# A change to a kernel

A Trainium2 kernel in raw Bass. Each change is traced through the code before it is run; then its result is given, and at the end why.

## The inputs

From the reference program:

~~~python
kernel_name = 'mk_cond_resid_d4_seqx_r4_c98ce7'
~~~

The reference program's inputs, by name, type and shape:

~~~text
x: float32 [32, 64, 1024]
itok_B_0_15: int32 [32]
itok_B_0_2: int32 [32]
itok_B_0_7: int32 [32]
L0_cond_weights: float32 [16, 64, 64]
L1_cond_W: float32 [1024, 1024]
L1_cond_lora_A: float32 [16, 1024, 16]
L1_cond_lora_B: float32 [16, 16, 1024]
L2_cond_W: float32 [1024, 1024]
L2_cond_lora_A: float32 [5, 1024, 32]
L2_cond_lora_B_w: float32 [1024, 32]
L3_cond_W: float32 [1024, 1024]
L3_cond_Wr: float32 [8, 1024]
L3_cond_A: float32 [8, 16, 1024]
L3_cond_B: float32 [8, 1024, 16]
~~~

## The kernel

This version passes the check below. Parts that the changes do not touch are left out, as marked.

~~~python
from contextlib import ExitStack
import concourse.bass as bass
from concourse import mybir
F32 = mybir.dt.float32
F32R = mybir.dt.float32r
I32 = mybir.dt.int32
U32 = mybir.dt.uint32
ALU = mybir.AluOpType
ACT = mybir.ActivationFunctionType
P = 128
BANK = 512
LANG_BIAS = 5.0
SCALE2 = 16 / 32
SCALE3 = 32.0 / 16.0
def cond_resid_kernel(nc, x, idx_adapter, idx_labeler, idx_language, w0, w1, a1, w2, a2, b2, w3, b3, out):
    B, T, D = out.shape
    _, NA, _, R1 = a1.shape
    _, NL, _, R2 = a2.shape
    E = w3.shape[2] - D - b3.shape[0]
    R3 = b3.shape[0] // E
    K = D // P
    PER = P // T
    NB = B // PER
    assert PER == 2 and K == 8 and D == 2 * BANK and E * R3 == P and NB % 2 == 0
    ER = E * R3
    C3 = ER + E
# ... lines 27 to 32 left out
    LORA = NA * R1 // P
    ROWS = LORA + K
# ... lines 35 to 39 left out
    ACC_A = 3 * (K + 1)
    ACC_B = 3 * ROWS
    def f32(ap):
        return ap.bitcast(F32)
    def above(engine, semaphore, value):
        if not isinstance(value, int) or value > 0:
            engine.wait_ge(semaphore, value)
# ... lines 47 to 57 left out
    def at(name, shape, dtype, offset):
        return nc.alloc_sbuf_tensor_at(name, shape, dtype, offset=offset)
# ... lines 60 to 64 left out
    EY = [Y0, Y0 + 8 * K * WIDTH[0], Y0 + 8 * K * (WIDTH[0] + WIDTH[1])]
    W2S = pair("w2s", [P, K, D], X0)
    KH = K // 2
    HALF = 4 * KH * BANK
    MR = [at("mr_left", [P, K, BANK], F32, X0 + 2 * HALF), at("mr_right", [P, K, BANK], F32, X0)]
    TR = [at(f"tr{n + 1}", [P, KH, BANK], F32, X0 + (4 + n) * HALF) for n in range(4)]
    LOW = dict(b11=X0 + 2 * HALF, b21=X0 + 3 * HALF, b22=X0 + HALF, **{f"t{n + 1}": X0 + (4 + n) * HALF for n in range(4)})
    HIGH = dict(b11=EY[2], t1=EY[2] + HALF, t2=EY[0], b21=EY[0] + HALF, t3=EY[0] + 2 * HALF,
                b22=EY[1], t4=EY[1] + HALF)
# ... lines 74 to 83 left out
    TBA = at("tba", [P, K, A2C], F32, Z0)
    TBC = at("tbc", [P, K, C3], F32, Z0 + 4 * K * A2C)
    W1T = [pair("w1t0", [P, K, P], Z0 + 27136), pair("w1t1", [P, K, P], Z0 + 18944)]
    raw = [at(f"raw{n}", [P, K, P], F32, R0 + 4096 * n) for n in range(2)]
# ... lines 88 to 92 left out
    def small(name, shape, dtype=F32):
        size = 4
        for n in shape[1:]:
            size *= n
        t = at(name, shape, dtype, q[0])
        q[0] += -(-size // 32) * 32
        return t
    ident = small("ident", [P, P])
    idx_a = small("idx_a", [1, B], I32)
    idx_l = small("idx_l", [1, B], I32)
    lang = small("lang", [P, B], I32)
    langf = small("langf", [P, NB])
    iota = small("iota", [P, E])
    bias = small("bias", [P, NB, E])
    lg = small("lg", [P, E])
    top = small("top", [P, 8])
    topi = small("topi", [P, 8], U32)
    topf = small("topf", [P, 2])
    ex = small("ex", [P, 1])
    den = small("den", [P, 1])
    gw = small("gw", [P, 2])
    gm = small("gm", [P, 2, E])
    gate = small("gate", [P, E])
    late = q[0]
    b2stage = small("b2stage", [SEG2, BANK], F32R)
    assert q[0] <= 229344
    q[0] = late
    XN = (small("xn_hi", [P, SC], F32R), small("xn_lo", [P, SC], F32R))
    GHT = [(small(f"ght{s}_hi", [P, P], F32R), small(f"ght{s}_lo", [P, P], F32R)) for s in range(2)]
    h1c = small("h1c", [P, 2 * SEG1], F32R)
# ... lines 123 to 128 stand in the diff
    b3raw = at("b3raw", [P, D], F32, EY[1] + 2 * HALF + 4 * D)
    assert EY[1] + 2 * HALF + 8 * D <= EY[2] and EY[2] + 2 * HALF + 8 * K * SC <= Z0
    B1C = D + C3 + PER * R2
    after_a2 = Z0 + 4 * K * A2C
    DS = pair("ds", [P, KH, P], after_a2 + 4 * B1C)
    b2s = at("b2s", [SEG2, D + C3], F32R, after_a2 + 4 * B1C + 4096)
# ... lines 135 to 137 left out
    tmp = small("tmp", [P, KH, P])
    h1T = [small(f"h1T{s}", [2 * SEG1, P], F32R) for s in range(2)]
    assert q[0] <= Z0 + 27136
    h2T = [at(f"h2T{s}", [SEG2, P], F32R, R0 + 11264 + 512 * s) for s in range(2)]
    XA = W1T[0]
    XB = pair("xb", [P, K, P], X0)
    ost = [at(f"ost{n}", [P, BANK], F32, a) for n, a in enumerate((after_a2 + 4 * B1C, after_a2 + 4 * B1C + 2048,
# ... lines 145 to 150 stand in the diff
    with ExitStack() as ctx:
        bank = [ctx.enter_context(nc.psum_tensor(f"bank{n}", [P, BANK], F32)) for n in range(8)]
        def sem(name):
            return ctx.enter_context(nc.semaphore(name))
        b1scr = nc.dram_tensor("b1scr", (NA, 3, R1, XC), F32).ap()
        b2scr = nc.dram_tensor("b2scr", (SEG2, D + C3), F32).ap()
# ... lines 157 to 163 left out
        s_raw = [sem(f"s_raw{n}") for n in range(2)]
        s_id = sem("s_id")
        s_cst = sem("s_cst")
# ... lines 167 to 179 left out
        s_acc = sem("s_acc")
        s_acch = sem("s_acch")
        s_accl = sem("s_accl")
        s_b2st = sem("s_b2st")
# ... lines 184 to 188 left out
        s_b2s = sem("s_b2s")
        s_b3 = sem("s_b3")
        s_b3h = sem("s_b3h")
        s_b3l = sem("s_b3l")
        s_bd = sem("s_bd")
        s_bdc = sem("s_bdc")
        s_s0h = sem("s_s0h")
        s_s0l = sem("s_s0l")
# ... lines 197 to 202 stand in the diff
        s_oph = sem("s_oph")
        s_opl = sem("s_opl")
        s_sel = sem("s_sel")
        s_a1c = sem("s_a1c")
        s_z = sem("s_z")
# ... lines 208 to 210 left out
        s_wide = sem("s_wide")
        s_cp = sem("s_cp")
        s_add = sem("s_add")
        s_xmh = sem("s_xmh")
        s_xml = sem("s_xml")
        s_small = sem("s_small")
# ... lines 217 to 223 left out
        s_dc = sem("s_dc")
        s_top = sem("s_top")
        s_ex = sem("s_ex")
        s_gh = sem("s_gh")
        s_mix = sem("s_mix")
        s_y = sem("s_y")
        s_ya = sem("s_ya")
        s_yd = sem("s_yd")
        s_st = [sem(f"s_st{n}") for n in range(4)]
        NP = NB // 2
        LAST = ROWS - 1 - LORA
# ... lines 235 to 248 stand in the diff
            if c == 0:
                places.append((F3C, WIDTH[0], b1scr_rows[:, :, :, D + A2COL[0]:XC]))
            return places
        TILES = ((0, 0), (0, 1), (1, 1), (1, 0))
        BA, BB, BC, BD_, YB, RT = 0, 1, 2, 3, 4, 6
        Z1, Z2 = slice(SC, SC + P), slice(SC + P, SC + 2 * P)
# ... lines 255 to 271 left out
        def _(sp):
# ... lines 273 to 300 left out
            def store_lora(r):
                dst = b1scr[r * P // R1:(r + 1) * P // R1]
# ... lines 303 to 382 left out
        def _(pool):
# ... lines 384 to 388 left out
            def add_identities(items):
                for kind, n in items:
# ... lines 391 to 400 left out
                    nc.gpsimd.tensor_tensor(blk, blk, ident[:, :], ALU.add).then_inc(s_diag, 1)
            def store_b2(m):
                c = ORDER[m]
                pool.wait_ge(s_accl, (K + 1) * (m + 1))
                pool.dma_start(b2scr[:, COLUMN[c]:COLUMN[c] + WIDTH_A[c]], f32(b2stage[:, 0:WIDTH_A[c]])).then_inc(s_b2st, 16)
# ... lines 406 to 413 left out
            def diagonal(b, s, free):
                pool.wait_ge(s_w0[s], 16 * b + 32 - 16 * s)
                nc.gpsimd.tensor_tensor(bdraw[s][:, :], bdraw[s][:, :], ident[:, :], ALU.add).then_inc(s_bdc, 1)
                there, spare = held(pool, 2 * b + 1), held(pool, free)
                pool.wait_ge(s_id, 2)
                above(pool, s_mix, spare)
                pool.wait_ge(s_bdc, there)
# ... lines 421 to 431 stand in the diff
                for at_, n, src in chosen:
                    nc.gpsimd.tensor_copy(S[0][:, :, at_:at_ + n], src).then_inc(s_a1c, 1)
                pool.wait_ge(s_id, 2)
                pool.wait_ge(s_a1c, there)
                for at_, n, src in chosen:
                    nc.gpsimd.tensor_tensor(S[1][:, :, at_:at_ + n], src, f32(S[0][:, :, at_:at_ + n]), ALU.subtract).then_inc(s_sel, 1)
            def combine(out_, a, b, op):
                return nc.gpsimd.tensor_tensor(out_, a, b, op).then_inc(s_tr, 1)
            def right_of(n, k):
                b12, b21, b22 = MR[1][:, k, :], MR[0][:, KH + k, :], MR[1][:, KH + k, :]
                if n == 2:
                    pool.wait_ge(s_tr, formed(1, k))
                    combine(TR[1][:, k, :], b22, TR[0][:, k, :], ALU.subtract)
                elif n == 3:
                    combine(TR[2][:, k, :], b22, b12, ALU.subtract)
                else:
                    pool.wait_ge(s_tr, formed(2, k))
                    combine(TR[3][:, k, :], b21, TR[1][:, k, :], ALU.subtract)
            def row_there(k):
                pool.wait_ge(s_ra, 4 * k + 4)
# ... lines 452 to 458 stand in the diff
                row_there(k)
                if k < KH:
                    combine(TR[0][:, k, :], MR[1][:, k, :], MR[0][:, k, :], ALU.subtract)
                else:
                    for n in (3, 2, 4):
                        right_of(n, k - KH)
# ... lines 465 to 503 stand in the diff
        @block.scalar
        def _(act):
            def g_hi(n):
# ... lines 507 to 513 left out
                nc.scalar.activation(G[c][0][:, k, :], graw[c][:, k, :], ACT.Copy).then_inc(s_g3h, 1)
            def w1_hi(r, u):
                if not (isinstance(r, int) and r == 0):
                    act.wait_ge(s_acc, ACC_A + 3 * (r - 1))
                if isinstance(r, int) and r < LORA:
                    act.wait_ge(s_raw[u], 16)
                else:
                    act.wait_ge(s_diag1, r - LORA + 1)
                nc.scalar.activation(W1T[u][0][:, :, :], raw[u][:, :, :], ACT.Copy).then_inc(s_w1h, 1)
# ... lines 523 to 536 left out
            for m, c in enumerate(ORDER):
                w = WIDTH_A[c]
                for ob in range(K + 1):
                    for g in BETWEEN.get((m, ob), ()):
                        g_hi(g)
                    if m == 2 and ob in (1, 2):
                        part = A2PART[ob - 1]
# ... lines 544 to 563 left out
            def rows_raw(r, u, chunks=(1, 2)):
                row = bass.ds(r - LORA, 1)
# ... lines 566 to 583 left out
            def split_hi(name, ks):
                nc.scalar.activation(MO[name][0][:, ks, :], RAWOF[name][:, ks, :], ACT.Copy).then_inc(s_mh, 1)
            def operand_hi(dst, src):
                nc.scalar.activation(dst, src, ACT.Copy).then_inc(s_oph, 1)
            def left_hi(p):
                act.wait_ge(s_raw[0], 16 * p + 16 * (ROWS // 2 + 1))
                above(act, s_add, 3 * p)
                operand_hi(XA[0][:, :, :], raw[0][:, :, :])
            def xn_hi(b, to):
                act.wait_ge(s_nar, b + 1)
                above(act, s_small, 3 * b - 2)
                nc.scalar.activation(XN[0][:, :], bank[to][:, 0:SC], ACT.Copy).then_inc(s_xnh, 1)
            def h1_t(b, s):
                act.wait_ge(s_th, 2 * b + 1)
                nc.scalar.activation(h1T[s][:, :], bank[RT + s][0:2 * SEG1, Z1], ACT.Copy).then_inc(s_hts, 1)
            def h2_t(b, s):
                act.wait_ge(s_th, 2 * b + 2)
                nc.scalar.activation(h2T[s][:, :], bank[RT + s][0:SEG2, Z2], ACT.Copy).then_inc(s_hts, 1)
            def ght_hi(b, s):
                act.wait_ge(s_tg, b + 1)
                nc.scalar.activation(GHT[s][0][:, :], bank[RT + s][:, Z1], ACT.Copy).then_inc(s_ghh, 1)
            def exp_of(b):
                act.wait_ge(s_top, b + 1)
# ... lines 607 to 659 stand in the diff
                h2_t(b1, 1)
                if not last:
                    left_hi(p + 1)
                act.wait_ge(s_wide, made + PRODUCT["p3"])
                xm_hi(1, bank[BD_])
                exp_of(b1)
# ... lines 666 to 701 stand in the diff
        @block.vector
        def _(dve):
            V = nc.vector
            def lo(dst, src, hi, signal):
                V.tensor_tensor(dst, src, f32(hi), ALU.subtract).then_inc(signal, 1)
# ... lines 707 to 713 left out
            V.memset(ex[:, :], 0.0).then_inc(s_tab, 1)
# ... lines 715 to 721 left out
            V.memset(f32(B2X[1][:, :, R2:2 * R2]), 0.0).then_inc(s_b2l, 1)
            n = 0
            for m, c in enumerate(ORDER):
                w = WIDTH_A[c]
                for ob in range(K + 1):
                    for g in BETWEEN.get((m, ob), ()):
                        g_lo(g)
                    if m == 2 and ob in (1, 2):
                        part = A2PART[ob - 1]
# ... lines 731 to 753 left out
            def rows_raw(r, u):
                row = bass.ds(r - LORA, 1)
                w = D - 2 * F3C
                dve.wait_ge(s_id, 2)
                dve.wait_ge(s_acc, 3 * r + (ACC_A + 1))
                for dst, lo_, n in ((TBC[:, row, :], w, C3), (TBA[:, row, 0:3 * R2], w + C3, 3 * R2), (MR[1][:, row, 2 * F3C - BANK:BANK], 0, w)):
                    V.tensor_copy(dst.rearrange("p a n -> p (a n)"), stage_bank(u, 0)[:, lo_:lo_ + n]).then_inc(s_rd, 1)
# ... lines 761 to 787 left out
            def split_lo(name, ks, hi_count):
                dve.wait_ge(s_mh, hi_count)
                lo(MO[name][1][:, ks, :], RAWOF[name][:, ks, :], MO[name][0][:, ks, :], s_ml)
            def operand_lo(dst, src, hi, count):
                dve.wait_ge(s_oph, count)
                lo(dst, src, hi, s_opl)
            def left_lo(p):
                operand_lo(XA[1][:, :, :], raw[0][:, :, :], XA[0][:, :, :], OPS * p + 1)
            def xn_lo(b, to):
                dve.wait_ge(s_xnh, b + 1)
                lo(XN[1][:, :], bank[to][:, 0:SC], XN[0][:, :], s_xnl)
            def xm_lo(slot, src, count):
                dve.wait_ge(s_xmh, count)
                lo(XM[slot][1], src[:, :], XM[slot][0], s_xml)
            def ght_lo(b, s):
                dve.wait_ge(s_ghh, b + 1)
                lo(GHT[s][1][:, :], bank[RT + s][:, Z1], GHT[s][0][:, :], s_ghl)
            STEPS = 13
            NARROW_STEPS = 2
            class Steps:
                def __init__(self, b, at_):
                    self.b, self.n = b, at_
                def then(self, ins):
                    ins.then_inc(s_dc, 1)
                    self.n += 1
                def hold(self):
                    dve.wait_ge(s_dc, self.n)
            def first_low_rank(b, s, steps):
# ... lines 816 to 825 left out
            def second_low_rank(b, s, steps):
# ... lines 827 to 837 left out
            def route(b, s, steps):
# ... lines 839 to 844 left out
                V.max(top[:, :], lg[:, :]).then_inc(s_top, 1)
# ... lines 846 to 850 left out
            def gates(b, s, steps):
# ... lines 852 to 857 left out
                steps.then(V.tensor_tensor(gw[:, 1:2], gw[:, 0:1], ex[:, :], ALU.mult))
                steps.hold()
                for m in range(2):
                    steps.then(V.tensor_scalar(gm[:, m, :], iota[:, :], topf[:, m:m + 1], gw[:, m:m + 1], ALU.is_equal, ALU.mult))
                steps.hold()
                steps.then(V.tensor_tensor(gate[:, :], gm[:, 0, :], gm[:, 1, :], ALU.add))
# ... lines 864 to 913 stand in the diff
                xm_lo(1, bank[BD_], 4 * p + 2)
                gates(b1, 1, steps)
# ... lines 916 to 948 stand in the diff
            def product(to, ob, c, ks):
                w = WIDTH_A[c]
                for k in ks:
# ... lines 952 to 981 left out
            def rows(r, u):
                for j, c in enumerate(ORDER):
                    if j == 0:
                        pe.wait_ge(s_w1l, r + 1)
                    if isinstance(r, int) and r == 0:
                        pe.wait_ge(s_accl, ACC_A - 2 + j)
                    elif isinstance(r, int) and LORA <= r < 2 + LORA:
                        pe.wait_ge(s_accl, ACC_A + 3 * (r - 2) + j + 1)
                    elif not isinstance(r, int):
                        if j == 0:
                            pe.wait_ge(s_rd, 3 * r + (3 - 3 * (2 + LORA)))
                        else:
                            pe.wait_ge(s_ra, 4 * r + (2 * j - 4 * (2 + LORA)))
# ... lines 995 to 998 left out
                    ins.then_inc(s_acc, 1)
            pe.wait_ge(s_a2l, 2)
            for r in range(2 + LORA):
                rows(r, r % 2)
            with pe.Fori(1 + LORA // 2, ROWS // 2) as i:
                rows(2 * i, 0)
# ... lines 1005 to 1010 stand in the diff
                        ins = nc.tensor.matmul(bank[to][:, 0:SC], left[a][:, k, :], S[z][:, k, :], start=(k == 0 and (a, z) == TERMS[0]),
                                               stop=(k == K - 1 and (a, z) == TERMS[-1]), skip_group_check=True)
                ins.then_inc(s_nar, 1)
            LEFT = dict(p1=(XA, 0), p5=(CS, 0), p6=(DS, 0), p2=(XA, KH), p7=(CS, 0), p3=(XB, 0), p4=(XB, KH))
            RIGHT = dict(p1="b11", p5="t1", p6="t2", p2="b21", p7="t3", p3="b22", p4="t4")
            TO = dict(p1=BA, p5=BC, p6=BB, p2=BA, p7=BB, p3=BD_, p4=BB)
            OPENS = ("p1", "p5", "p6")
            def part(name, lo_, hi_):
# ... lines 1019 to 1023 left out
                if hi_ == 3 * KH:
                    ins.then_inc(s_wide, 1)
            def mixed(b, s):
                pe.wait_ge(s_bd, b + 1)
                pe.wait_ge(s_xnl, b + 1)
                for a, z in TERMS:
                    ins = nc.tensor.matmul(bank[RT + s][:, 0:SC], BD[s][a][:, :], XN[z][:, :], start=(a, z) == TERMS[0],
                                           stop=(a, z) == TERMS[-1], skip_group_check=True)
                ins.then_inc(s_small, 1)
            def h1_across(b, s):
                pe.wait_ge(s_h1c, 2 * b + 2)
                nc.tensor.matmul(bank[RT + s][0:2 * SEG1, Z1], f32(h1c[:, :]), ident[:, :], is_transpose=True, start=False, stop=True,
                                 skip_group_check=True).then_inc(s_th, 1)
            def h1_into(b, s, p):
                pe.wait_ge(s_hts, 2 * b + 1)
                pe.wait_ge(s_b1s[s], 64 * p + 64)
                nc.tensor.matmul(bank[RT + s][:, 0:C3 + PER * R2], h1T[s][:, :], b1s[s][:, D:], start=False, stop=True,
                                 skip_group_check=True).then_inc(s_small, 1)
            def h2_across(b, s):
                pe.wait_ge(s_h2c, 2 * b + 2)
                nc.tensor.matmul(bank[RT + s][0:SEG2, Z2], f32(h2c[:, :, :]).rearrange("p m r -> p (m r)"), ident[:, :], is_transpose=True,
                                 start=False, stop=True, skip_group_check=True).then_inc(s_th, 1)
            def h2_into(b, s):
                pe.wait_ge(s_hts, 2 * b + 2)
                nc.tensor.matmul(bank[RT + s][:, 0:C3], h2T[s][:, :], b2s[:, D:D + C3], start=False, stop=True,
                                 skip_group_check=True).then_inc(s_small, 1)
            def gated_across(b, s):
                pe.wait_ge(s_gh, b + 1)
                nc.tensor.transpose(bank[RT + s][:, Z1], gh[:, :, :].rearrange("p e r -> p (e r)"), ident[:, :]).then_inc(s_tg, 1)
            def tile(p, n, first, last):
# ... lines 1054 to 1061 left out
                ins.then_inc(s_mix, 1)
                nc.tensor.matmul(to[:, :], h1T[s][:, :], b1s[s][:, cols], start=False, stop=False, skip_group_check=True)
                nc.tensor.matmul(to[:, :], h2T[s][:, :], b2s[:, cols], start=False, stop=False, skip_group_check=True)
                pe.wait_ge(s_ghl, 2 * p + s + 1)
                if first and n == 0:
                    pe.wait_ge(s_b3l, 1)
# ... lines 1068 to 1139 stand in the diff
_OUTS = [((32, 64, 1024), "float32")]
def lay_out(x, itok_B_0_15, itok_B_0_2, itok_B_0_7, L0_cond_weights, L1_cond_W, L1_cond_lora_A, L1_cond_lora_B,
            L2_cond_W, L2_cond_lora_A, L2_cond_lora_B_w, L3_cond_W, L3_cond_Wr, L3_cond_A, L3_cond_B):
    import numpy as _np
# ... lines 1144 to 1147 left out
    D = x.shape[2]
# ... lines 1149 to 1178 left out
~~~

## The check

Each version is built for the chip and then run in the instruction-level simulator with its race detector on. The run must end, and the outputs must be finite and agree with the reference within bounds. A version can fail by a data race, a semaphore race, a deadlock, NaN or inf, wrong values, a read of memory that it has not written, or a refusal by the build. The simulator fills memory that was never written with NaN and refuses most reads of bytes that still belong to an earlier tile.

## Change 1, to the kernel above

~~~diff
--- before.py
+++ after.py
@@ -123,6 +123,7 @@
     gh = at("gh", [P, E, R3], F32, q[0])
     h2c = small("h2c", [P, 4, R2], F32R)
     assert q[0] <= 229344
+    print("LEFT", 229344 - q[0])
     S = pair("s", [P, K, SC], EY[2] + 2 * HALF)
     CS = pair("cs", [P, KH, P], EY[0] + 3 * HALF)
     B3 = pair("b3", [P, D], EY[1] + 2 * HALF)
@@ -145,6 +146,7 @@
                                                                  X0 + 2048, X0 + 6144))]
     def wide(t):
         return t.rearrange("p k n -> p (k n)")
+    sum0 = at("sum0", [P, KH, P], F32, after_a2 + 4 * B1C + 2048)
     held_p1 = at("held_p1", [P, BANK], F32, Z0 + 27136)
     held_p5 = at("held_p5", [P, BANK], F32, Z0 + 27136 + 4096)
     XM = [[wide(CS[z][:, :, :]) for z in range(2)], [wide(XB[z][:, 0:KH, :]) for z in range(2)]]
@@ -197,6 +199,7 @@
         s_ra = sem("s_ra")
         s_rd = sem("s_rd")
         s_tr = sem("s_tr")
+        s_trd = sem("s_trd")
         s_mh = sem("s_mh")
         s_ml = sem("s_ml")
         s_sum = sem("s_sum")
@@ -235,14 +238,14 @@
         OPS = 6
         PRODUCTS = 7
         PRODUCT = {n: i + 1 for i, n in enumerate(("p1", "p5", "p6", "p2", "p7", "p3", "p4"))}
-        SPLIT_HI = {n: i + 1 for i, n in enumerate(("b11", "t1", "t2a", "b21a", "t3a", "t2b", "b21b", "t3b", "b22", "t4"))}
-        SPLIT_LO = {n: i + 1 for i, n in enumerate(("b11", "t1a", "t2a", "b21a", "t1b", "t2b", "b21b", "t3a", "t3b", "b22", "t4"))}
+        SPLIT_HI = {n: i + 1 for i, n in enumerate(("b11", "t1", "t2a", "b21a", "t2b", "b21b", "t3a", "t3b", "b22", "t4"))}
+        SPLIT_LO = {n: i + 1 for i, n in enumerate(("b11", "t1a", "t2a", "t1b", "t2b", "b21a", "b21b", "t3a", "t3b", "b22", "t4"))}
+        BACK_SUM = {n: i + 1 for i, n in enumerate(("t2", "t4", "t3"))}
         FRONT, BACK, WHOLE = slice(0, KH - 1), slice(KH - 1, KH), slice(0, KH)
         def formed(combination, k):
             if combination == 1:
                 return k + 1
-            n = KH + 3 * k
-            return n + (dict(t3=1, t2=2, t4=3) if k < KH - 1 else dict(t2=1, t4=2, t3=3))[f"t{combination}"]
+            return KH + 3 * k + dict(t3=1, t2=2, t4=3)[f"t{combination}"]
         def in_place(b1scr_rows, c):
             runs = [(0, WIDTH[2])] if c == 2 else [(0, F3C)]
             places = [(lo, hi, b1scr_rows[:, :, :, COLUMN[c] + lo:COLUMN[c] + hi]) for lo, hi in runs]
@@ -421,11 +424,12 @@
                 nc.gpsimd.tensor_copy(BD[s][0][:, :], bdraw[s][:, :]).then_inc(s_bdc, 1)
                 pool.wait_ge(s_bdc, 2 * b + 2)
                 nc.gpsimd.tensor_tensor(BD[s][1][:, :], bdraw[s][:, :], f32(BD[s][0][:, :]), ALU.subtract).then_inc(s_bd, 1)
-            def select(b):
+            def choose(b):
                 a = [pool.value_load(idx_a[0:1, bass.ds(PER * b + h, 1)], min_val=0, max_val=NA - 1) for h in range(PER)]
                 l = [pool.value_load(idx_l[0:1, bass.ds(PER * b + h, 1)], min_val=0, max_val=NL - 1) for h in range(PER)]
-                chosen = [(C3 + h * R2, R2, TBA[:, :, bass.ds(l[h] * R2, R2)]) for h in range(PER)] \
+                return [(C3 + h * R2, R2, TBA[:, :, bass.ds(l[h] * R2, R2)]) for h in range(PER)] \
                     + [(C3 + PER * R2 + h * R1, R1, a1raw[:, bass.ds(a[h], 1), :, :].rearrange("p a k r -> p (a k) r")) for h in range(PER)]
+            def take(b, chosen):
                 free, there = held(pool, b), held(pool, 4 * b + 4)
                 pool.wait_ge(s_id, 2)
                 above(pool, s_nar, free)
@@ -452,7 +456,7 @@
                 pool.wait_ge(s_rd, 3 * k + 3)
             def first_sum(p):
                 pool.wait_ge(s_raw[1], 16 * p + 16 * (ROWS // 2 + 1))
-                above(pool, s_opl, OPS * p)
+                pool.wait_ge(s_opl, OPS * p)
                 nc.gpsimd.tensor_tensor(tmp[:, :, :], raw[1][:, 0:KH, :], raw[1][:, KH:K, :], ALU.add).then_inc(s_sum, 1)
             pool.wait_ge(s_b1st, 16 * 12 * LORA)
             for k in range(K - 1):
@@ -465,39 +469,45 @@
             pool.wait_ge(s_idx, 48)
             pool.wait_ge(s_bdz, 2)
             pool.wait_ge(s_a1, 16)
+            r11, r12, r21, r22 = [raw[n // 2][:, n % 2 * KH:(n % 2 + 1) * KH, :] for n in range(4)]
+            pool.wait_ge(s_raw[1], 16 * (ROWS // 2 + 1))
+            nc.gpsimd.tensor_tensor(sum0[:, :, :], r21, r22, ALU.add).then_inc(s_sum, 1)
             diagonal(0, 0, 0)
             diagonal(1, 1, 0)
+            chosen = choose(0)
             pool.wait_ge(s_acc, ACC_A + ACC_B - 2)
             pool.wait_ge(s_rd, 3 * LAST + 2)
             pool.wait_ge(s_ra, 4 * LAST + 2)
-            select(0)
-            row_there(LAST)
-            right_of(2, KH - 1)
+            take(0, chosen)
+            pool.wait_ge(s_raw[0], 16 * (ROWS // 2 + 1))
+            pool.wait_ge(s_opl, 2)
+            nc.gpsimd.tensor_tensor(sum0[:, :, :], sum0[:, :, :], r11, ALU.subtract).then_inc(s_sum, 1)
             pool.wait_ge(s_acc, ACC_A + ACC_B)
-            first_sum(0)
-            right_of(4, KH - 1)
+            pool.wait_ge(s_sum, 2)
+            nc.gpsimd.tensor_tensor(tmp[:, :, :], r12, sum0[:, :, :], ALU.subtract).then_inc(s_sum, 1)
             nc.gpsimd.memset(f32(b1s[0][:, D + C3:]), 0.0).then_inc(s_b1z, 1)
             pool.wait_ge(s_s0l, 1)
             nc.gpsimd.memset(f32(b1s[1][:, D + C3:]), 0.0).then_inc(s_b1z, 1)
-            right_of(3, KH - 1)
+            take(1, choose(1))
+            pool.wait_ge(s_opl, 4)
+            nc.gpsimd.tensor_tensor(r21, r11, r21, ALU.subtract).then_inc(s_sum, 1)
+            def next_blocks(p):
+                take(2 * p + 2, choose(2 * p + 2))
+                first_sum(p + 1)
+                take(2 * p + 3, choose(2 * p + 3))
+                diagonal(2 * p + 2, 0, 4 * p + 2)
+                diagonal(2 * p + 3, 1, 4 * p + 4)
+            next_blocks(0)
             def pair_sums(p, last):
-                r11, r12, r21 = raw[0][:, 0:KH, :], raw[0][:, KH:K, :], raw[1][:, 0:KH, :]
                 pool.wait_ge(s_raw[0], 16 * p + 16 * (ROWS // 2 + 1))
                 pool.wait_ge(s_opl, OPS * p + 2)
                 nc.gpsimd.tensor_tensor(tmp[:, :, :], tmp[:, :, :], r11, ALU.subtract).then_inc(s_sum, 1)
-                if isinstance(p, int) and p == 0:
-                    select(1)
                 pool.wait_ge(s_opl, OPS * p + 3)
                 nc.gpsimd.tensor_tensor(tmp[:, :, :], r12, tmp[:, :, :], ALU.subtract).then_inc(s_sum, 1)
                 pool.wait_ge(s_opl, OPS * p + 4)
                 nc.gpsimd.tensor_tensor(r21, r11, r21, ALU.subtract).then_inc(s_sum, 1)
                 if not last:
-                    select(2 * p + 2)
-                    first_sum(p + 1)
-                    select(2 * p + 3)
-                    diagonal(2 * p + 2, 0, 4 * p + 2)
-                    diagonal(2 * p + 3, 1, 4 * p + 4)
-            pair_sums(0, False)
+                    next_blocks(p)
             with pool.Fori(1, NP - 1) as p:
                 pair_sums(p, False)
             pair_sums(NP - 1, True)
@@ -607,53 +617,103 @@
                 nc.scalar.activation(ex[:, :], top[:, 0:1], ACT.Exp, bias=top[:, 1:2], scale=-1.0).then_inc(s_ex, 1)
             def xm_hi(slot, src):
                 nc.scalar.activation(XM[slot][0], src[:, :], ACT.Copy).then_inc(s_xmh, 1)
+            def held_back(p, name, dst, src):
+                act.wait_ge(s_wide, PRODUCTS * p + PRODUCT[name])
+                nc.scalar.activation(dst[:, :], src[:, :], ACT.Copy).then_inc(s_cp, 1)
+            def last_tiles_hi(p):
+                act.wait_ge(s_add, 3 * p + 3)
+                act.wait_ge(s_mix, 4 * p + 1)
+                xm_hi(0, bank[BC])
+                act.wait_ge(s_y, 4 * p + 1)
+                nc.scalar.activation(ost[0][:, :], bank[YB][:, :], ACT.Copy).then_inc(s_ya, 1)
+                act.wait_ge(s_wide, PRODUCTS * p + PRODUCT["p4"])
+                act.wait_ge(s_mix, 4 * p + 2)
+                xm_hi(1, bank[BB])
+                act.wait_ge(s_y, 4 * p + 3)
+                nc.scalar.activation(ost[2][:, :], bank[YB][:, :], ACT.Copy).then_inc(s_ya, 1)
+            def first_pair_hi():
+                act.wait_ge(s_acc, ACC_A + ACC_B - 2)
+                act.wait_ge(s_ra, 4 * KH)
+                act.wait_ge(s_rd, 3 * KH)
+                split_hi("b11", WHOLE)
+                act.wait_ge(s_tr, formed(1, KH - 1))
+                split_hi("t1", WHOLE)
+                rows_raw(ROWS - 1, 1, [1])
+                act.wait_ge(s_sum, 1)
+                operand_hi(CS[0][:, :, :], sum0[:, :, :])
+                act.wait_ge(s_rd, 3 * LAST + 1)
+                nc.scalar.activation(S[0][:, :, 0:C3], TBC[:, :, :], ACT.Copy).then_inc(s_s0h, 1)
+                act.wait_ge(s_tr, formed(2, KH - 2))
+                split_hi("t2", FRONT)
+                rows_raw(ROWS - 1, 1, [2])
+                act.wait_ge(s_ra, 4 * LAST)
+                split_hi("b21", FRONT)
+                act.wait_ge(s_trd, BACK_SUM["t2"])
+                split_hi("t2", BACK)
+                act.wait_ge(s_ra, 4 * LAST + 4)
+                split_hi("b21", BACK)
+                split_hi("t3", FRONT)
+                act.wait_ge(s_trd, BACK_SUM["t3"])
+                split_hi("t3", BACK)
+                act.wait_ge(s_sum, 2)
+                operand_hi(DS[0][:, :, :], sum0[:, :, :])
+                act.wait_ge(s_raw[1], 16 * (ROWS // 2 + 1))
+                operand_hi(XB[0][:, :, :], raw[1][:, :, :])
+                act.wait_ge(s_b2st, 16 * 3)
+                xn_hi(0, YB)
+                held_back(0, "p1", held_p1, bank[BA])
+                held_back(0, "p5", held_p5, bank[BC])
+                h1_t(0, 0)
+                act.wait_ge(s_rd, 3 * LAST + 3)
+                split_hi("b22", WHOLE)
+                h2_t(0, 0)
+                act.wait_ge(s_sum, 4)
+                operand_hi(CS[0][:, :, :], r21)
+                xn_hi(1, YB)
+                operand_hi(XB[0][:, 0:KH, :], tmp[:, :, :])
+                act.wait_ge(s_trd, BACK_SUM["t4"])
+                split_hi("t4", WHOLE)
+                h1_t(1, 1)
+                exp_of(0)
+                act.wait_ge(s_wide, PRODUCT["p7"])
+                xm_hi(0, bank[BA])
+                act.wait_ge(s_b3, 16)
+                nc.scalar.activation(B3[0][:, :], b3raw[:, :], ACT.Copy).then_inc(s_b3h, 1)
+                h2_t(1, 1)
+                left_hi(1)
+                act.wait_ge(s_wide, PRODUCT["p3"])
+                xm_hi(1, bank[BD_])
+                ght_hi(0, 0)
+                exp_of(1)
+                xn_hi(2, YB + 1)
+                ght_hi(1, 1)
+                last_tiles_hi(0)
             def pair_hi(p, last):
                 b0, b1 = 2 * p, 2 * p + 1
-                first = isinstance(p, int) and p == 0
                 made = PRODUCTS * p
                 act.wait_ge(s_sum, 4 * p + 1)
-                if not first:
-                    act.wait_ge(s_mix, 4 * p - 1)
+                act.wait_ge(s_mix, 4 * p - 1)
                 operand_hi(CS[0][:, :, :], tmp[:, :, :])
-                if first:
-                    act.wait_ge(s_tr, formed(2, KH - 1))
-                    split_hi("t2", BACK)
-                    split_hi("b21", BACK)
+                h1_t(b0, 0)
                 act.wait_ge(s_sum, 4 * p + 2)
-                if not first:
-                    act.wait_ge(s_st[0], 16 * p)
-                    act.wait_ge(s_st[1], 16 * p)
+                act.wait_ge(s_st[0], 16 * p)
+                act.wait_ge(s_st[1], 16 * p)
                 operand_hi(DS[0][:, :, :], tmp[:, :, :])
-                h1_t(b0, 0)
-                act.wait_ge(s_wide, made + PRODUCT["p1"])
-                nc.scalar.activation(held_p1[:, :], bank[BA][:, :], ACT.Copy).then_inc(s_cp, 1)
+                held_back(p, "p1", held_p1, bank[BA])
                 act.wait_ge(s_raw[1], 16 * p + 16 * (ROWS // 2 + 1))
-                if first:
-                    act.wait_ge(s_tr, formed(3, KH - 1))
-                else:
-                    act.wait_ge(s_mix, 4 * p)
-                    act.wait_ge(s_st[2], 16 * p)
-                    act.wait_ge(s_st[3], 16 * p)
+                act.wait_ge(s_mix, 4 * p)
+                act.wait_ge(s_st[2], 16 * p)
+                act.wait_ge(s_st[3], 16 * p)
                 operand_hi(XB[0][:, :, :], raw[1][:, :, :])
-                if first:
-                    split_hi("t3", BACK)
                 h2_t(b0, 0)
-                act.wait_ge(s_wide, made + PRODUCT["p5"])
-                nc.scalar.activation(held_p5[:, :], bank[BC][:, :], ACT.Copy).then_inc(s_cp, 1)
+                held_back(p, "p5", held_p5, bank[BC])
                 act.wait_ge(s_sum, 4 * p + 4)
-                operand_hi(CS[0][:, :, :], raw[1][:, 0:KH, :])
-                if first:
-                    split_hi("b22", WHOLE)
+                operand_hi(CS[0][:, :, :], r21)
                 exp_of(b0)
                 xn_hi(b1, YB)
                 act.wait_ge(s_sum, 4 * p + 3)
                 operand_hi(XB[0][:, 0:KH, :], tmp[:, :, :])
-                if first:
-                    split_hi("t4", WHOLE)
                 ght_hi(b0, 0)
-                if first:
-                    act.wait_ge(s_b3, 16)
-                    nc.scalar.activation(B3[0][:, :], b3raw[:, :], ACT.Copy).then_inc(s_b3h, 1)
                 h1_t(b1, 1)
                 act.wait_ge(s_wide, made + PRODUCT["p7"])
                 xm_hi(0, bank[BA])
@@ -666,36 +726,11 @@
                 if not last:
                     xn_hi(b0 + 2, YB + 1)
                 ght_hi(b1, 1)
-                act.wait_ge(s_add, 3 * p + 3)
-                act.wait_ge(s_mix, 4 * p + 1)
-                xm_hi(0, bank[BC])
-                act.wait_ge(s_y, 4 * p + 1)
-                nc.scalar.activation(ost[0][:, :], bank[YB][:, :], ACT.Copy).then_inc(s_ya, 1)
-                act.wait_ge(s_wide, made + PRODUCT["p4"])
-                act.wait_ge(s_mix, 4 * p + 2)
-                xm_hi(1, bank[BB])
-                act.wait_ge(s_y, 4 * p + 3)
-                nc.scalar.activation(ost[2][:, :], bank[YB][:, :], ACT.Copy).then_inc(s_ya, 1)
-            act.wait_ge(s_acc, ACC_A + ACC_B - 2)
-            act.wait_ge(s_ra, 4 * KH)
-            act.wait_ge(s_rd, 3 * KH)
-            split_hi("b11", WHOLE)
-            act.wait_ge(s_tr, formed(1, KH - 1))
-            split_hi("t1", WHOLE)
-            act.wait_ge(s_rd, 3 * LAST + 1)
-            nc.scalar.activation(S[0][:, :, 0:C3], TBC[:, :, :], ACT.Copy).then_inc(s_s0h, 1)
-            rows_raw(ROWS - 1, 1, [1])
+                last_tiles_hi(p)
+            r21 = raw[1][:, 0:KH, :]
+            act.wait_ge(s_acc, ACC_A + ACC_B - 3)
             left_hi(0)
-            act.wait_ge(s_tr, formed(2, KH - 2))
-            split_hi("t2", FRONT)
-            act.wait_ge(s_ra, 4 * LAST)
-            act.wait_ge(s_rd, 3 * LAST)
-            split_hi("b21", FRONT)
-            split_hi("t3", FRONT)
-            rows_raw(ROWS - 1, 1, [2])
-            act.wait_ge(s_b2st, 16 * 3)
-            xn_hi(0, YB)
-            pair_hi(0, False)
+            first_pair_hi()
             with act.Fori(1, NP - 1) as p:
                 pair_hi(p, False)
             pair_hi(NP - 1, True)
@@ -864,50 +899,105 @@
                 steps.hold()
                 V.tensor_tensor(gh[:, :, :], nar[:, 0:ER].rearrange("p (e r) -> p e r", e=E),
                                 gate[:, :].unsqueeze(2).to_broadcast([P, E, R3]), ALU.mult).then_inc(s_gh, 1)
-            def pair_lo(p, last):
-                b0, b1 = 2 * p, 2 * p + 1
-                first = isinstance(p, int) and p == 0
-                made, ops = PRODUCTS * p, OPS * p
-                steps = Steps(p, 2 * STEPS * p)
-                operand_lo(CS[1][:, :, :], tmp[:, :, :], CS[0][:, :, :], ops + 2)
-                if first:
-                    dve.wait_ge(s_tr, formed(4, KH - 1))
-                    split_lo("t2", BACK, SPLIT_HI["t2b"])
-                first_low_rank(b0, 0, steps)
-                operand_lo(DS[1][:, :, :], tmp[:, :, :], DS[0][:, :, :], ops + 3)
-                if first:
-                    split_lo("b21", BACK, SPLIT_HI["b21b"])
-                second_low_rank(b0, 0, steps)
-                operand_lo(XB[1][:, :, :], raw[1][:, :, :], XB[0][:, :, :], ops + 4)
-                if first:
-                    dve.wait_ge(s_tr, formed(3, KH - 1))
-                    split_lo("t3", FRONT, SPLIT_HI["t3a"])
-                route(b0, 0, steps)
-                operand_lo(CS[1][:, :, :], raw[1][:, 0:KH, :], CS[0][:, :, :], ops + 5)
-                dve.wait_ge(s_wide, made + PRODUCT["p6"])
+            def sum_p1(p):
+                dve.wait_ge(s_wide, PRODUCTS * p + PRODUCT["p6"])
                 dve.wait_ge(s_cp, 2 * p + 1)
                 V.tensor_tensor(bank[BB][:, :], bank[BB][:, :], held_p1[:, :], ALU.add).then_inc(s_add, 1)
-                if first:
-                    split_lo("t3", BACK, SPLIT_HI["t3b"])
+            def sum_p5(p):
                 dve.wait_ge(s_add, 3 * p + 1)
                 dve.wait_ge(s_cp, 2 * p + 2)
                 V.tensor_tensor(bank[BD_][:, :], bank[BB][:, :], held_p5[:, :], ALU.add).then_inc(s_add, 1)
+            def sum_p7(p):
+                dve.wait_ge(s_wide, PRODUCTS * p + PRODUCT["p7"])
+                V.tensor_tensor(bank[BC][:, :], bank[BB][:, :], held_p5[:, :], ALU.add).then_inc(s_add, 1)
+            def last_tiles_lo(p):
+                xm_lo(0, bank[BC], 4 * p + 3)
+                xm_lo(1, bank[BB], 4 * p + 4)
+                for n in (1, 3):
+                    dve.wait_ge(s_y, 4 * p + n + 1)
+                    V.tensor_copy(ost[n][:, :], bank[YB + 1][:, :]).then_inc(s_yd, 1)
+            def back_sum(n, a, b):
+                row = slice(KH - 1, KH)
+                V.tensor_tensor(TR[n - 1][:, row, :], a, b, ALU.subtract).then_inc(s_trd, 1)
+            def first_pair_lo(steps):
+                left_lo(0)
+                rows_raw(ROWS - 1, 1)
+                dve.wait_ge(s_tr, formed(1, KH - 1))
+                split_lo("b11", WHOLE, SPLIT_HI["b11"])
+                dve.wait_ge(s_tr, formed(2, KH - 2))
+                split_lo("t1", FRONT, SPLIT_HI["t1"])
+                operand_lo(CS[1][:, :, :], sum0[:, :, :], CS[0][:, :, :], 2)
+                dve.wait_ge(s_s0h, 1)
+                lo(S[1][:, :, 0:C3], TBC[:, :, :], S[0][:, :, 0:C3], s_s0l)
+                dve.wait_ge(s_tr, formed(4, KH - 2))
+                split_lo("t2", FRONT, SPLIT_HI["t2a"])
+                b12, b22, b21 = MR[1][:, KH - 1:KH, :], MR[1][:, K - 1:K, :], MR[0][:, K - 1:K, :]
+                dve.wait_ge(s_ra, 4 * LAST + 4)
+                dve.wait_ge(s_rd, 3 * LAST + 3)
+                back_sum(2, b22, TR[0][:, BACK, :])
+                dve.wait_ge(s_trd, BACK_SUM["t2"])
+                split_lo("t1", BACK, SPLIT_HI["t1"])
+                back_sum(4, b21, TR[1][:, BACK, :])
+                back_sum(3, b22, b12)
+                dve.wait_ge(s_trd, BACK_SUM["t4"])
+                split_lo("t2", BACK, SPLIT_HI["t2b"])
+                split_lo("b21", FRONT, SPLIT_HI["b21a"])
+                dve.wait_ge(s_sum, 3)
+                operand_lo(DS[1][:, :, :], sum0[:, :, :], DS[0][:, :, :], 3)
+                split_lo("b21", BACK, SPLIT_HI["b21b"])
+                operand_lo(XB[1][:, :, :], raw[1][:, :, :], XB[0][:, :, :], 4)
+                dve.wait_ge(s_b2st, 16 * 3)
+                V.memset(f32(h1c[:, :]), 0.0).then_inc(s_z, 1)
+                xn_lo(0, YB)
+                dve.wait_ge(s_z, 1)
+                dve.wait_ge(s_cst, E + 4)
+                first_low_rank(0, 0, steps)
+                split_lo("t3", FRONT, SPLIT_HI["t3a"])
+                second_low_rank(0, 0, steps)
+                sum_p1(0)
+                split_lo("t3", BACK, SPLIT_HI["t3b"])
+                sum_p5(0)
+                operand_lo(CS[1][:, :, :], r21, CS[0][:, :, :], 5)
+                split_lo("b22", WHOLE, SPLIT_HI["b22"])
+                xn_lo(1, YB)
+                operand_lo(XB[1][:, 0:KH, :], tmp[:, :, :], XB[0][:, 0:KH, :], 6)
+                first_low_rank(1, 1, steps)
+                split_lo("t4", WHOLE, SPLIT_HI["t4"])
+                route(0, 0, steps)
+                sum_p7(0)
+                gates(0, 0, steps)
+                second_low_rank(1, 1, steps)
+                xm_lo(0, bank[BA], 1)
+                dve.wait_ge(s_b3h, 1)
+                lo(B3[1][:, :], b3raw[:, :], B3[0][:, :], s_b3l)
+                left_lo(1)
+                xm_lo(1, bank[BD_], 2)
+                ght_lo(0, 0)
+                route(1, 1, steps)
+                gates(1, 1, steps)
+                xn_lo(2, YB + 1)
+                ght_lo(1, 1)
+                last_tiles_lo(0)
+            def pair_lo(p, last, steps):
+                b0, b1 = 2 * p, 2 * p + 1
+                ops = OPS * p
+                operand_lo(CS[1][:, :, :], tmp[:, :, :], CS[0][:, :, :], ops + 2)
+                first_low_rank(b0, 0, steps)
+                operand_lo(DS[1][:, :, :], tmp[:, :, :], DS[0][:, :, :], ops + 3)
+                second_low_rank(b0, 0, steps)
+                operand_lo(XB[1][:, :, :], raw[1][:, :, :], XB[0][:, :, :], ops + 4)
+                route(b0, 0, steps)
+                operand_lo(CS[1][:, :, :], r21, CS[0][:, :, :], ops + 5)
                 gates(b0, 0, steps)
-                if first:
-                    split_lo("b22", WHOLE, SPLIT_HI["b22"])
+                sum_p1(p)
+                sum_p5(p)
                 xn_lo(b1, YB)
                 operand_lo(XB[1][:, 0:KH, :], tmp[:, :, :], XB[0][:, 0:KH, :], ops + 6)
                 first_low_rank(b1, 1, steps)
                 ght_lo(b0, 0)
-                if first:
-                    split_lo("t4", WHOLE, SPLIT_HI["t4"])
                 second_low_rank(b1, 1, steps)
-                dve.wait_ge(s_wide, made + PRODUCT["p7"])
-                V.tensor_tensor(bank[BC][:, :], bank[BB][:, :], held_p5[:, :], ALU.add).then_inc(s_add, 1)
+                sum_p7(p)
                 xm_lo(0, bank[BA], 4 * p + 1)
-                if first:
-                    dve.wait_ge(s_b3h, 1)
-                    lo(B3[1][:, :], b3raw[:, :], B3[0][:, :], s_b3l)
                 route(b1, 1, steps)
                 if not last:
                     left_lo(p + 1)
@@ -916,33 +1006,12 @@
                 if not last:
                     xn_lo(b0 + 2, YB + 1)
                 ght_lo(b1, 1)
-                xm_lo(0, bank[BC], 4 * p + 3)
-                xm_lo(1, bank[BB], 4 * p + 4)
-                for n in (1, 3):
-                    dve.wait_ge(s_y, 4 * p + n + 1)
-                    V.tensor_copy(ost[n][:, :], bank[YB + 1][:, :]).then_inc(s_yd, 1)
-            rows_raw(ROWS - 1, 1)
-            dve.wait_ge(s_tr, formed(1, KH - 1))
-            split_lo("b11", WHOLE, SPLIT_HI["b11"])
-            dve.wait_ge(s_tr, formed(2, KH - 2))
-            split_lo("t1", FRONT, SPLIT_HI["t1"])
-            dve.wait_ge(s_s0h, 1)
-            lo(S[1][:, :, 0:C3], TBC[:, :, :], S[0][:, :, 0:C3], s_s0l)
-            left_lo(0)
-            dve.wait_ge(s_tr, formed(4, KH - 2))
-            split_lo("t2", FRONT, SPLIT_HI["t2a"])
-            split_lo("b21", FRONT, SPLIT_HI["b21a"])
-            dve.wait_ge(s_b2st, 16 * 3)
-            V.memset(f32(h1c[:, :]), 0.0).then_inc(s_z, 1)
-            dve.wait_ge(s_tr, formed(2, KH - 1))
-            split_lo("t1", BACK, SPLIT_HI["t1"])
-            xn_lo(0, YB)
-            dve.wait_ge(s_z, 1)
-            dve.wait_ge(s_cst, E + 4)
-            pair_lo(0, False)
+                last_tiles_lo(p)
+            r21 = raw[1][:, 0:KH, :]
+            first_pair_lo(Steps(0, 0))
             with dve.Fori(1, NP - 1) as p:
-                pair_lo(p, False)
-            pair_lo(NP - 1, True)
+                pair_lo(p, False, Steps(p, 2 * STEPS * p))
+            pair_lo(NP - 1, True, Steps(NP - 1, 2 * STEPS * (NP - 1)))
         @block.tensor
         def _(pe):
             TERMS = ((0, 0), (0, 1), (1, 0))
@@ -1005,6 +1074,8 @@
                 rows(2 * i + 1, 1)
             def narrow(b, left, to):
                 pe.wait_ge(s_sel, 4 * b + 4)
+                if isinstance(b, int) and b == 0:
+                    pe.wait_ge(s_s0l, 1)
                 above(pe, s_xnl, b)
                 for k in range(K):
                     for a, z in TERMS:
@@ -1068,72 +1139,109 @@
                 for a, z in TERMS:
                     ins = nc.tensor.matmul(to[:, :], GHT[s][a][:, :], B3[z][:, cols], start=False, stop=(a, z) == TERMS[-1], skip_group_check=True)
                 ins.then_inc(s_y, 1)
+            def first_pair_products():
+                def there(split):
+                    pe.wait_ge(s_ml, SPLIT_LO[split])
+                part("p1", 0, 12)
+                pe.wait_ge(s_opl, 2)
+                there("t1a")
+                part("p5", 0, 9)
+                there("t1b")
+                part("p5", 9, 12)
+                narrow(0, XA, YB)
+                pe.wait_ge(s_opl, 3)
+                there("t2b")
+                part("p6", 0, 5)
+                mixed(0, 0)
+                part("p6", 5, 11)
+                h1_across(0, 0)
+                part("p6", 11, 12)
+                pe.wait_ge(s_cp, 1)
+                there("b21b")
+                part("p2", 0, 5)
+                h1_into(0, 0, 0)
+                part("p2", 5, 12)
+                pe.wait_ge(s_opl, 4)
+                h2_across(0, 0)
+                narrow(1, XB, YB)
+                pe.wait_ge(s_b2s, 16)
+                h2_into(0, 0)
+                pe.wait_ge(s_add, 2)
+                pe.wait_ge(s_opl, 5)
+                there("t3b")
+                part("p7", 0, 6)
+                mixed(1, 1)
+                part("p7", 6, 12)
+                pe.wait_ge(s_opl, 6)
+                there("b22")
+                h1_across(1, 1)
+                part("p3", 0, 6)
+                h1_into(1, 1, 0)
+                part("p3", 6, 12)
+                pe.wait_ge(s_add, 3)
+                there("t4")
+                h2_across(1, 1)
+                part("p4", 0, 8)
+                gated_across(0, 0)
+                h2_into(1, 1)
+                part("p4", 8, 12)
+                pe.wait_ge(s_opl, 7)
+                narrow(2, XA, YB + 1)
+                tile(0, 0, True, False)
+                gated_across(1, 1)
+                for n in range(1, 4):
+                    tile(0, n, True, False)
             def pair_products(p, last):
                 b0, b1 = 2 * p, 2 * p + 1
-                first = isinstance(p, int) and p == 0
-                def there(split):
-                    if first:
-                        pe.wait_ge(s_ml, SPLIT_LO[split])
-                there("b11")
                 part("p1", 0, 5)
                 mixed(b0, 0)
                 part("p1", 5, 11)
                 h1_across(b0, 0)
                 part("p1", 11, 12)
                 pe.wait_ge(s_opl, OPS * p + 2)
-                there("t1b")
-                part("p5", 0, 3)
+                part("p5", 0, 4)
                 h1_into(b0, 0, p)
-                part("p5", 3, 11)
+                part("p5", 4, 11)
                 h2_across(b0, 0)
                 part("p5", 11, 12)
                 pe.wait_ge(s_opl, OPS * p + 3)
-                there("t2b")
                 part("p6", 0, 4)
-                if first:
-                    pe.wait_ge(s_b2s, 16)
                 h2_into(b0, 0)
                 part("p6", 4, 12)
                 pe.wait_ge(s_opl, OPS * p + 4)
                 narrow(b1, XB, YB)
                 pe.wait_ge(s_cp, 2 * p + 1)
-                there("b21b")
-                part("p2", 0, 6)
+                part("p2", 0, 9)
                 mixed(b1, 1)
-                part("p2", 6, 12)
+                part("p2", 9, 12)
                 gated_across(b0, 0)
                 pe.wait_ge(s_add, 3 * p + 2)
                 pe.wait_ge(s_opl, OPS * p + 5)
-                there("t3b")
-                part("p7", 0, 1)
+                part("p7", 0, 3)
                 h1_across(b1, 1)
-                part("p7", 1, 6)
+                part("p7", 3, 8)
                 h1_into(b1, 1, p)
-                part("p7", 6, 12)
+                part("p7", 8, 12)
                 pe.wait_ge(s_opl, OPS * p + 6)
-                there("b22")
-                part("p3", 0, 2)
+                part("p3", 0, 3)
                 h2_across(b1, 1)
-                part("p3", 2, 8)
+                part("p3", 3, 9)
                 h2_into(b1, 1)
-                part("p3", 8, 12)
+                part("p3", 9, 12)
                 pe.wait_ge(s_add, 3 * p + 3)
-                there("t4")
                 part("p4", 0, 12)
                 if not last:
                     pe.wait_ge(s_opl, OPS * p + 7)
                     narrow(b0 + 2, XA, YB + 1)
                 gated_across(b1, 1)
                 for n in range(4):
-                    tile(p, n, first, last)
+                    tile(p, n, False, last)
             pe.wait_ge(s_rd, 3 * LAST + 3)
             pe.wait_ge(s_ra, 4 * LAST + 2)
             pe.wait_ge(s_ml, SPLIT_LO["b11"])
-            pe.wait_ge(s_s0l, 1)
             pe.wait_ge(s_opl, 1)
             nc.tensor.matmul(bank[BD_][:, :], XA[0][:, 0, :], MO["b11"][0][:, 0, :], start=True, stop=True, skip_group_check=True)
-            narrow(0, XA, YB)
-            pair_products(0, False)
+            first_pair_products()
             with pe.Fori(1, NP - 1) as p:
                 pair_products(p, False)
             pair_products(NP - 1, True)
~~~

### Trace

1. Hunks in order.
 - A `print`; `sum0` at `after_a2 + 4 * B1C + 2048`; semaphore `s_trd`.
 - `SPLIT_HI`/`SPLIT_LO` reordered, `BACK_SUM` added, `formed` simplified.
 - Pool: `select` split into `choose` and `take`; the first pair's sums go through `sum0`; the last-row combinations leave Pool.
 - Scalar: `first_pair_hi` replaces the `first` branches; `left_hi(0)` moves to the front.
 - Vector: `first_pair_lo`, `back_sum`, and a new order of low-rank, route and gate work.
 - TensorE: `first_pair_products` with a new interleave; the steady pair's `part` boundaries shift.

2. `sum0` bytes. `DS` is a pair of [P, 4, 128] at `after_a2 + 4 * B1C`, 2048 bytes per half, so `sum0` lies on one half, taken to be `DS[1]` (`pair` is left out). Does the lo write destroy a value still needed? Vector runs `dve.wait_ge(s_sum, 3)` before `operand_lo(DS[1], sum0, DS[0], 3)`. The third `s_sum` is `tmp = r12 - sum0`, the last other reader. The write is elementwise in place. Closed.

3. `s_sum` and `s_opl` counts. Pool: sum0 add 1, subtract r11 2, tmp 3, r21 4, then `first_sum(1)` 5 = 4p+1 at p=1. Vector: `left_lo(0)` 1, CS 2, DS 3, XB 4, CS 5, XB half 6, `left_lo(1)` 7. Scalar's `s_oph` has the same order. The sum0 update waits `s_opl` 2, r21 waits 4, `first_sum(1)` waits 6. All agree.

4. Split counts. Scalar issues b11, t1, t2F, b21F, t2B, b21B, t3F, t3B, b22, t4. Reordered `SPLIT_HI` lists b11, t1, t2a, b21a, **t2b** fifth, b21b, t3a, t3b, so the sequence must match exactly: the code reads `split_hi("b21", FRONT)`, then the wait on `s_trd`, then `split_hi("t2", BACK)`. The dictionary has "t2a", "b21a", "t2b", "b21b". They match. Vector issues b11, t1F, t2F, t1B, t2B, b21F, b21B, t3F, t3B, b22, t4, matching `SPLIT_LO` 1 to 11.

5. The LOW copies sit on the raw data. Can a lo split overwrite an operand still needed? t1 back follows `s_trd` 1, t2 back follows `s_trd` 2, b21 front follows `formed(4, KH - 2)`, and b22 follows t3's back hi split, which waited `s_trd` 3. XB covers b12 at X0; Scalar writes it only after `s_trd` 3. Closed.

6. `left_hi(0)` early. XA is `W1T[0]`, last read by row ROWS-2, which ends at ACC_A + 3(ROWS-1) = ACC_A + ACC_B - 3. That is the new wait. `held_p1` and `held_p5` lie on XA, which `narrow(0)` reads; Scalar runs `xn_hi(0, YB)`, waiting `s_nar` 1, first. Closed.

7. PSUM in the first pair. p2 into BA waits `s_cp` 1; p7 into BB waits `s_add` 2; p4 into BB waits `s_add` 3; p3 adds to BD_, whose bits the dummy matmul set. The Trainium skill's PSUM page says a matmul without the first flag adds where the bit is set, and Vector writes do not change bits. This agrees with the intended seeding.

8. Steps counter. `Steps.n` runs over the new order first(0), second(0), first(1), route(0), gates(0), second(1), route(1), gates(1). It follows program order and `s_dc` ends at 26 = 2·13, where the loop at p=1 starts. Closed.

9. That order moves two users of shared bytes. The layout has `gh = at("gh", [P, E, R3], F32, q[0])` and next `h2c = small("h2c", [P, 4, R2], F32R)`. `at` does not advance `q`, so `gh` and `h2c` begin at one address. Does block 0's `gh` reach TensorE before block 1's `h2c` lands on it?
 - Before the change, Vector ran `gates(b0)`, then `ght_lo(b0, 0)`, then `second_low_rank(b1)`. `ght_lo` waits `s_ghh`, which Scalar raises after `s_tg`, raised by `gated_across`. TensorE ran `gated_across(b0, 0)` before p7 and `h2_across(b1, 1)` in p3. So `gh` was consumed first.
 - After it, Vector runs `gates(0, 0, steps)` directly followed by `second_low_rank(1, 1, steps)`; `ght_lo(0, 0)` comes later.

10. TensorE's new order: `h2_across(1, 1)`, `part("p4", 0, 8)`, `gated_across(0, 0)`. `h2_across(1, 1)` waits `s_h2c` 2·1+2 = 4, so all block-1 writes of `h2c` are complete before it starts. Then `gated_across(0, 0)` waits `s_gh` 1, long since true, and transposes `gh`. The bytes there are block 1's h2c values, not block 0's gated vector.

11. Could a wait save it? The body of `second_low_rank` is left out. A wait there on `s_tg` 1 would block Vector before `h2c`, while TensorE stands at `h2_across(1, 1)` needing `s_h2c` 4 ahead of the `gated_across` that raises `s_tg`: a cycle. Without it, the overwrite is ordered by semaphores and not a race. No possible wait on that path delivers block 0's `gh` intact. The printed lines show no such wait.

12. Effect. Rows of both blocks' pair still compute finite numbers, but GHT[0] for block 0 holds low-rank values. `tile(0, n, ...)` multiplies `GHT[s]` by B3, so block 0's expert part of all 1024 columns is wrong. The written bytes are initialised, so no NaN follows.

13. The steady pair keeps `gates(b0)`, `ght_lo(b0)`, `second_low_rank(b1)`, with `gated_across(b0)` before `h2_across(b1)`. It is unaffected. Pool's order from `take(1)` to `next_blocks(0)` waits only on narrow products that TensorE issues without needing later Pool work; no cycle appears there.

14. Weighing. The clobbered `gh` of block 0 is met on every schedule. A deadlock would need a hidden wait on `s_tg`; the printed lines instead lead to a completed run with wrong values in the first block. The forecast is wrong values, with a hang as the alternative.

Verdict before the run: it gives wrong values (chance of passing: 6 in 100).

### Result

The version failed with a data race.

~~~text
RaceCondition: Single-core race (core 0)
WRITE(h2c_150) without proper synchronization with prior op WRITE(gh_149) which is DVE instruction #175, but this WRITE is only synchronized with DVE instructions through #174.
Prior Instruction I-2653 : DVE TensorTensor wait:S[s_dc]>=15 out=[dt.float32@gh_149_set:[[128, 128], [1, 128]]] in=[dt.float32@bank6_set:[[512, 128], [1, 128]], dt.float32@gate_140_set:[[8, 128], [1, 8], [0, 16]]] op=AluOpType.mult  update:S[s_gh]++1
Current Instruction I-2655 : DVE TensorScalarPtr wait:S[s_small]>=5 out=[dt.float32r@h2c_150_set:[[128, 64], [1, 96]]] in=[dt.float32@bank7_set+136:[[512, 64], [0, 3], [1, 32]], 0.5] op0=AluOpType.mult reverse0=False op1=AluOpType.bypass reverse1=False apply_transpose=False is_tensor_scalar_addr=False is_scalar_tensor_tensor=False is_tensor_tensor_scan=False negate_second_output=False  update:S[s_dc]++1
~~~

## Trying a fix

Steps 9 to 11 found it: `gh_149`, written by `gates(0, 0, steps)`, is the prior write, and `h2c_150`, written by `second_low_rank(1, 1, steps)` after `s_small` 5, the current one. Vector is synchronized only through #174, not #175. The repair needs both an `s_tg` wait and TensorE's transpose moved ahead.

~~~diff
--- before.py
+++ after.py
@@ -967,4 +967,5 @@
                 sum_p7(0)
                 gates(0, 0, steps)
+                dve.wait_ge(s_tg, 1)
                 second_low_rank(1, 1, steps)
                 xm_lo(0, bank[BA], 1)
@@ -1181,7 +1182,7 @@
                 pe.wait_ge(s_add, 3)
                 there("t4")
+                gated_across(0, 0)
                 h2_across(1, 1)
                 part("p4", 0, 8)
-                gated_across(0, 0)
                 h2_into(1, 1)
                 part("p4", 8, 12)
~~~

The chain `s_gh` 1, transpose, `s_tg` 1 now orders both the write and the read of `gh` before `h2c`. `gated_across(0, 0)` needs only route, `exp_of(0)` and gates of block 0, none of which needs `h2_across(1, 1)`, so no cycle appears. No count changes. The remaining risk is a later fault that this race hid, in the left-out bodies or the tail of the first pair. Chance of passing: 80 in 100.

The patched version passed the check.

The run confirms that the race is gone and the outputs agree; the patched version was not run on a chip. The patch cures the fault and gives up part of the new interleave. "Steps 9 to 11 found it" is false of the race: they found the shared bytes and the lost order, and step 11 denied a race. "needs both" holds at most while the bytes stay shared and `gates(0, 0, steps)` stays ahead of `second_low_rank(1, 1, steps)`. "needs only route, `exp_of(0)` and gates" is false: `sum_p7(0)` stands before gates, and `exp_of(0)` follows `h1_t(1, 1)`. Neither needs `h2_across(1, 1)`. Neither hunk was tested alone.

## Why change 1 failed

The deciding rule is the message's: a later write to shared bytes has to be synchronized with the earlier write itself, even when both are on Vector. The `gh` multiply signals only `s_gh`, never `s_dc`, and the fifth `s_small` comes from `h1_into(1, 1, 0)`, which does not depend on `gh`. Before the change `ght_lo(b0, 0)` stood between them; its `s_ghh` wait follows `gated_across`, hence `s_gh`.

With the writes landing in program order a chip would also give wrong values in the failing version: `h2_across(1, 1)` waits for `s_h2c` to reach 4 and precedes `gated_across(0, 0)`, so the transpose reads bytes where `h2c` has overwritten `gh`. That follows from the code; not run.

The trace in hindsight. Steps 9 to 12 reached the alias, the lost `ght_lo` and the late `gated_across`, yet named the wrong failure. Step 11 is false where it says "the overwrite is ordered by semaphores and not a race." Step 10 had shown only that the `h2c` writes precede TensorE's read. The other pair, the `gh` write and the `h2c` write on Vector, was never traced to a wait.

The printed lines show otherwise: `ALU.mult).then_inc(s_gh, 1)` bypasses `steps.then`, no later counted step with its `steps.hold()` stands between it and the first `h2c` write, and no printed Vector line waits on `s_gh`. The Trainium skill's VectorE page says the drain between ops is not a data-visibility fence; its measurement there is of a read after a write, not of two writes. The kernel's own `steps.hold()` calls between dependent Vector ops point the same way.

Step 11's cycle argument holds for TensorE's order in the failing version, which is why the wait on `s_tg` came with the move of `gated_across(0, 0)`.

Step 2 is false where it calls the subtract into `tmp` "the last other reader" of `sum0`: Scalar's `operand_hi(DS[0][:, :, :], sum0[:, :, :])` reads it too, and waits only for `s_sum` 2. The wait for `s_oph` 3 inside `operand_lo` orders that read before the write, so the conclusion stands.

Step 13 is also false where it says that Pool, from `take(1)` to `next_blocks(0)`, waits only on narrow products: `pool.wait_ge(s_opl, 4)` stands between them and waits on Vector. Its conclusion of no cycle stands, since the patched version keeps that order and passed.

Step 14 then forecast a completed run with wrong values, with a hang as the alternative, and left out the race that the checker meets at the second write.

To carry over. When Vector work is reordered around two names at one address, check every pair of accesses, including two writes on the same engine, and find a wait, or an explicit drain, from which the earlier write's completion follows.
